# A change to a kernel

A Trainium2 kernel in Tile for eight cores. Each change is traced through the code before it is run; then its result is given, and at the end why.

## The inputs

From the reference program:

~~~python
kernel_name = 'mk_seq_postln_d1_jaxref_r8_56b916'
_drawn_inputs = setup_float32
def setup_float32(seed: int=0):
    np.random.seed(seed)
    _w = jnp.asarray
    def _L0_attn_setup():
        import jax, jax.numpy as jnp
        import numpy as np
        D_MODEL = 256
        N_QUERY = 4
        N_HEAD = 8
        D_HEAD = D_MODEL // (N_QUERY * N_HEAD)
        D_KV = D_HEAD * N_HEAD
        BATCH, SEQ = (2, 256)
        key = jax.random.key(0)
        ks = jax.random.split(key, 5)
        w_scale = 1.0 / np.sqrt(D_MODEL).astype(np.float32)
        x = jax.random.normal(ks[0], (BATCH, SEQ, D_MODEL), jnp.float32)
        Wq = jax.random.normal(ks[1], (D_MODEL, D_MODEL), jnp.float32) * w_scale
        Wk = jax.random.normal(ks[2], (D_KV, D_MODEL), jnp.float32) * w_scale
        Wv = jax.random.normal(ks[3], (D_KV, D_MODEL), jnp.float32) * w_scale
        memory = jax.random.normal(ks[4], (D_KV, D_KV), jnp.float32) * 0.02
        memory_norm = jnp.ones((D_KV, 1), jnp.float32)
        memory_weight = jnp.ones((1,), jnp.float32)
        return dict(x=x, Wq=Wq, Wk=Wk, Wv=Wv, memory=memory, memory_norm=memory_norm, memory_weight=memory_weight)
    _L0_attn_in = _L0_attn_setup()
    def _L0_ffn_setup():
        import jax, jax.numpy as jnp
        import numpy as np
        D_MODEL = 256
        D_EXPERT = 1024
        EPS = 1e-08
        def ternary_quant(w):
            scale = jnp.mean(jnp.abs(w)) + EPS
            q = jnp.clip(jnp.round(w / scale), -1.0, 1.0) * scale
            return w + jax.lax.stop_gradient(q - w)
        key = jax.random.key(0)
        k_x, k_up, k_gate, k_down = jax.random.split(key, 4)
        std_in = 1.0 / np.sqrt(D_MODEL)
        std_exp = 1.0 / np.sqrt(D_EXPERT)
        return {'x': jax.random.normal(k_x, (4, 256, D_MODEL), dtype=jnp.float32), 'W_up': jax.random.normal(k_up, (D_EXPERT, D_MODEL), dtype=jnp.float32) * std_in, 'W_gate': jax.random.normal(k_gate, (D_EXPERT, D_MODEL), dtype=jnp.float32) * std_in, 'W_down': jax.random.normal(k_down, (D_MODEL, D_EXPERT), dtype=jnp.float32) * std_exp}
    _L0_ffn_in = _L0_ffn_setup()
    _d = {'L0_attn_x': _L0_attn_in['x'], 'L0_attn_Wq': _L0_attn_in['Wq'], 'L0_attn_Wk': _L0_attn_in['Wk'], 'L0_attn_Wv': _L0_attn_in['Wv'], 'L0_attn_memory': _L0_attn_in['memory'], 'L0_attn_memory_norm': _L0_attn_in['memory_norm'], 'L0_attn_memory_weight': _L0_attn_in['memory_weight'], 'L0_ffn_W_up': _L0_ffn_in['W_up'], 'L0_ffn_W_gate': _L0_ffn_in['W_gate'], 'L0_ffn_W_down': _L0_ffn_in['W_down']}
    _x0 = _d['L0_attn_x']
    _d['L0_attn_x'] = jax.random.normal(jax.random.fold_in(jax.random.key(0), 1), (2, 1024, 256), dtype=_x0.dtype)
    del _x0
    return _d
def setup_float32(seed=0):
    import zlib
    import numpy as np
    out = dict(_drawn_inputs(seed))
    spreads = {'L0_attn_memory_norm': (1.0, 0.2)}
    factors = {}
    for name, (base, spread) in spreads.items():
        noise = np.random.default_rng([zlib.crc32(name.encode()), seed]).standard_normal(out[name].shape)
        drawn = base * np.exp(spread * noise) if base else spread * noise
        out[name] = jnp.asarray(drawn.astype(out[name].dtype))
    for name, factor in factors.items():
        out[name] = (out[name] * factor).astype(out[name].dtype)
    return out
def setup_inputs():
    return {k: jnp.asarray(v).astype(jnp.bfloat16) for k, v in setup_float32(0).items()}
~~~

## The kernel

This version passes the check below.

~~~python
import concourse.bass as bass
import concourse.tile as tile
from concourse import mybir
from concourse.libnrt import (
    PhysicalAddress,
    get_dma_mask_from_physical,
    logical_to_physical_core_id,
)
from concourse.masks import make_identity
FP32 = mybir.dt.float32
BF16 = mybir.dt.bfloat16
I32 = mybir.dt.int32
ALU = mybir.AluOpType
AF = mybir.ActivationFunctionType
AX = mybir.AxisListType
ENG = mybir.EngineType
NH, NQ, DH, D, T, E = 8, 4, 8, 256, 1024, 1024
SCALE = float(DH) ** -0.5
def input_shard_spec():
    return {"L0_attn_x": ("core_a", None, None)}
def compute(nc, tc, ins, yall, cp, wp, ppool, ps_o, ps_m):
    x = ins["L0_attn_x"]
    wq, wk, wv = ins["L0_attn_Wq"], ins["L0_attn_Wk"], ins["L0_attn_Wv"]
    mem, mnorm, mweight = ins["L0_attn_memory"], ins["L0_attn_memory_norm"], ins["L0_attn_memory_weight"]
    wup, wgate, wdown = ins["L0_ffn_W_up"], ins["L0_ffn_W_gate"], ins["L0_ffn_W_down"]
    V, S, P, G, SP = nc.vector, nc.scalar, nc.tensor, nc.gpsimd, nc.sync
    xs = cp.tile([128, 4, 2, D], BF16, name="xs")
    wqs = cp.tile([128, 2, D], BF16, name="wqs")
    wks = cp.tile([64, D], BF16, name="wks")
    wvs = cp.tile([64, D], BF16, name="wvs")
    mem2b = cp.tile([128, 2, 65], BF16, name="mem2b")
    mw = cp.tile([128, 1], BF16, name="mw")
    ident = cp.tile([128, 128], BF16, name="ident")
    wqp = cp.tile([128, 2, NQ, 2, 128], BF16, name="wqp")
    wkp = cp.tile([128, 2, 2, 128], BF16, name="wkp")
    va = cp.tile([128, 8, NH, DH + 1], BF16, name="va")
    ones = cp.tile([128, 128], FP32, name="ones")
    wut = cp.tile([128, 2, E], BF16, name="wut")
    wgt = cp.tile([128, 2, E], BF16, name="wgt")
    wdt = cp.tile([128, 8, D], BF16, name="wdt")
    S.dma_start(out=wqs[:], in_=wq[:, :].rearrange("(o p) d -> p o d", p=128))
    S.dma_start(out=wks[:], in_=wk[:, :])
    S.preload_act_table(AF.Exp)
    wz = cp.tile([128, 128], BF16, name="wz")
    V.memset(wz[:].bitcast(I32), 0)
    V.memset(wqp[:].bitcast(I32), 0)
    make_identity(nc, ident[:])
    G.memset(wkp[:], 0.0)
    G.dma_start(out=wvs[:], in_=wv[:, :])
    G.memset(va[:, :, :, DH : DH + 1], 1.0)
    G.memset(ones[:], 1.0)
    G.dma_start(out=mw[:], in_=mweight[None, :].to_broadcast([128, 1]))
    mem2 = cp.tile([128, 2, 65], FP32, name="mem2")
    G.memset(mem2b[:], 0.0)
    for o in range(2):
        G.dma_start(out=mem2b[o * 64 : o * 64 + 64, o, 0:64], in_=mem[:, :])
        G.dma_start(out=mem2b[o * 64 : o * 64 + 64, o, 64:65], in_=mnorm[:, :])
    G.tensor_copy(mem2[:], mem2b[:])
    j = SP.partition_id() & 3
    for c in range(4):
        off = ((j + c) & 3) * 256
        SP.dma_start(
            out=xs[:, c, :, :],
            in_=x[0, bass.ds(off, 256), :].rearrange("(t p) d -> p t d", p=128),
        )
    SP.dma_start_transpose(out=wut[:], in_=wup[:, :])
    SP.dma_start_transpose(out=wgt[:], in_=wgate[:, :])
    SP.dma_start_transpose(out=wdt[:], in_=wdown[:, :])
    wvt = cp.tile([128, 2, 64], BF16, name="wvt")
    xt = cp.tile([128, 8, 2, 128], BF16, name="xt")
    kp = cp.tile([128, 2, T], BF16, name="kp")
    qp = cp.tile([128, 2, 2, NQ, 128], BF16, name="qp")
    hpool = tc.tile_pool(name="ps_h", bufs=1, space=bass.MemoryType.PSUM)
    ps_h = hpool.__enter__()
    hb = [ps_h.tile([128, 512], FP32, name="hb%d" % n) for n in range(6)]
    ho = ps_o.tile([128, 512], FP32, name="ho", tag="o")
    wqT = [hb[n][:, 0:128].bitcast(BF16) for n in (0, 1)]
    xT = [hb[n][:, 0:128].bitcast(BF16).rearrange("p (dh t) -> p dh t", dh=2) for n in (2, 3)]
    q0 = [hb[n][:, 0:256] for n in (4, 5)]
    k0 = [hb[n][:, 128:256] for n in (0, 3)]
    wkT = ho[:, 0:64].bitcast(BF16).rearrange("p (dh q) -> p dh q", dh=2)
    hm = ps_m.tile([128, 512], FP32, name="m", tag="m")
    def warm_head(n):
        for _ in range(n):
            P.matmul(hm[:, 0:128], wz[:], wz[:], start=True, stop=True)
    warm_head(19)
    for dh in range(2):
        for o in range(2):
            P.transpose(
                wqT[dh][:, o * 128 : (o + 1) * 128], wqs[:, o, dh * 128 : (dh + 1) * 128], ident[:]
            )
    wqp_v = wqp[:].rearrange("p dh q g (r i) -> p dh (q g r) i", r=4)
    V.tensor_copy(wqp_v[:, 0, :, 0:8], wqT[0].rearrange("p (n i) -> p n i", i=8))
    S.copy(wqp_v[:, 1, :, 0:8], wqT[1].rearrange("p (n i) -> p n i", i=8))
    wqc = cp.tile([128, 2, D], BF16, name="wqc")
    G.tensor_copy(wqc[:].rearrange("p dh (n i) -> p dh n i", i=8), wqp_v[:, :, :, 0:8])
    for dh in range(2):
        P.transpose(wkT[:, dh, :], wks[:, dh * 128 : (dh + 1) * 128], ident[0:64, 0:64])
    V.tensor_copy(
        wkp[:].rearrange("p dh g (r i) -> p (dh g r) i", r=4)[:, :, 0:8],
        wkT.rearrange("p dh (n i) -> p (dh n) i", i=8),
    )
    warm_head(4)
    def x_transpose(dst, c, t):
        for dh in range(2):
            P.transpose(dst[:, dh, :], xs[:, c, t, dh * 128 : (dh + 1) * 128], ident[:])
    def k_proj(dst, g, lo, n):
        for dh in range(2):
            P.matmul(
                dst.rearrange("p (t s) -> p t s", t=n),
                wkp[:, dh, g, :],
                xt[:, lo : lo + n, dh, :],
                start=dh == 0,
                stop=dh == 1,
            )
    def q_proj(dst, g, b, qs=range(NQ)):
        for k, q in enumerate(qs):
            for dh in range(2):
                P.matmul(
                    dst[:, k * 128 : (k + 1) * 128],
                    wqp[:, dh, q, g, :],
                    xt[:, b, dh, :],
                    start=dh == 0,
                    stop=dh == 1,
                )
    def v_proj(dst, c):
        for t in range(2):
            for dh in range(2):
                P.matmul(
                    dst[:, t * 64 : (t + 1) * 64],
                    xt[:, c * 2 + t, dh, :],
                    wvt[:, dh, :],
                    start=dh == 0,
                    stop=dh == 1,
                )
    def v_evac(src, c):
        V.tensor_copy(
            va[:, 2 * c : 2 * c + 2, :, 0:8], src.rearrange("p (t h i) -> p t h i", t=2, h=NH)
        )
    x_transpose(xT[0], 0, 0)
    x_transpose(xT[1], 0, 1)
    S.copy(xt[:, 0], xT[0])
    V.tensor_copy(xt[:, 1], xT[1])
    warm_head(4)
    k_proj(k0[0], 0, 0, 1)
    q_proj(q0[0], 0, 0, (0, 1))
    V.tensor_copy(kp[:, 0, 0:128], k0[0])
    q_proj(q0[1], 0, 0, (2, 3))
    k_proj(k0[1], 0, 1, 1)
    V.tensor_copy(qp[:, 0, 0, 0:2, :], q0[0].rearrange("p (q s) -> p q s", q=2))
    S.copy(qp[:, 0, 0, 2:4, :], q0[1].rearrange("p (q s) -> p q s", q=2))
    V.tensor_copy(kp[:, 0, 128:256], k0[1])
    hpool.__exit__(None, None, None)
    order = [
        (t, h) for c in range(4) for g in range(2) for t in (2 * c, 2 * c + 1) for h in range(4 * g, 4 * g + 4)
    ]
    units = [(0, t, h) for t, h in order]
    units += [(1, t, h) for t in range(8) for h in range(4)]
    left = {4: 0, 5: 0, 6: 0, 7: 0}
    for hs in ((4, 5, 6), (7, 4, 5), (6, 7, 4), (5, 6, 7), (4, 5, 6), (7, 4, 5), (4, 6, 7), (4, 5, 6)) + (
        (4, 5, 7),
        (5, 6, 7),
        (6, 7),
    ):
        for h in hs:
            units.append((1, left[h], h))
            left[h] += 1
    groups = [units[u : u + 3] for u in range(0, len(units), 3)]
    NG = len(groups)
    sc, pts, ops = {}, {}, {}
    spool = tc.tile_pool(name="ps_s", bufs=2, space=bass.MemoryType.PSUM, reuse_waits="tile")
    ps_s = spool.__enter__()
    def scores(i):
        sc[i] = ps_s.tile([128, 1536], FP32, name="sps", tag="s")
        for k, (b, t, h) in enumerate(groups[i]):
            g, r = h // 4, h % 4
            P.matmul(
                sc[i][:, k * 512 : (k + 1) * 512],
                kp[32 * r : 32 * r + 32, g, t * 128 : (t + 1) * 128],
                qp[32 * r : 32 * r + 32, g, b, :, :],
                start=True,
                stop=True,
            )
    def expo(i):
        n = len(groups[i]) * 512
        pts[i] = ppool.tile([128, 1536], BF16, name="pt")
        S.activation(pts[i][:, 0:n], sc[i][:, 0:n], AF.Exp, scale=SCALE)
    def pv(i, only=None):
        for k, (b, t, h) in enumerate(groups[i]):
            if only is not None and b != only:
                continue
            first = b not in ops
            if first:
                ops[b] = ps_o.tile([128, 512], FP32, name="ops", tag="o")
            for q in range(NQ):
                o = (h * NQ + q) * (DH + 1)
                P.matmul(
                    ops[b][:, o : o + DH + 1],
                    pts[i][:, k * 512 + q * 128 : k * 512 + (q + 1) * 128],
                    va[:, t, h, :],
                    start=first and q == 0,
                    stop=t == 7,
                    skip_group_check=True,
                )
    scores(0)
    m = ps_m.tile([128, 512], FP32, name="m", tag="m")
    k_proj(m[:, 0:256], 1, 0, 2)
    V.tensor_copy(kp[:, 1, 0:256], m[:, 0:256])
    scores(1)
    for n, pool in ((0, ps_o), (1, ps_m)):
        q1 = pool.tile([128, 512], FP32, name="q1", tag="o" if n == 0 else "m")
        q_proj(q1, 1, 0, (2 * n, 2 * n + 1))
        V.tensor_copy(
            qp[:, 1, 0, 2 * n : 2 * n + 2, :], q1[:, 0:256].rearrange("p (q s) -> p q s", q=2)
        )
    slots = {i: [] for i in range(NG)}
    def xchunk(c, vc, wv_too=False):
        mm = ps_m.tile([128, 512], FP32, name="m", tag="m")
        xTc = mm[:, 0:256].bitcast(BF16).rearrange("p (t dh s) -> p t dh s", t=2, dh=2)
        wvT = mm[:, 384:448].bitcast(BF16).rearrange("p (dh q) -> p dh q", dh=2)
        if vc is not None:
            v_proj(mm[:, 256:384], vc)
        if wv_too:
            for dh in range(2):
                P.transpose(wvT[:, dh, :], wvs[:, dh * 128 : (dh + 1) * 128], ident[0:64, 0:64])
        if c is not None:
            for t in range(2):
                x_transpose(xTc[:, t], c, t)
            V.tensor_copy(xt[:, 2 * c : 2 * c + 2], xTc)
        if wv_too:
            V.tensor_copy(wvt[:], wvT)
        if vc is not None:
            v_evac(mm[:, 256:384], vc)
    def kchunk(c, g, vc=None):
        mm = ps_m.tile([128, 512], FP32, name="m", tag="m")
        if vc is not None:
            v_proj(mm[:, 256:384], vc)
        k_proj(mm[:, 0:256], g, 2 * c, 2)
        if vc is not None:
            v_evac(mm[:, 256:384], vc)
        V.tensor_copy(kp[:, g, c * 256 : (c + 1) * 256], mm[:, 0:256])
    slots[0].append(lambda: xchunk(1, None, True))
    slots[1].append(lambda: kchunk(1, 0, 0))
    slots[2].append(lambda: kchunk(1, 1))
    slots[4].append(lambda: xchunk(2, 1))
    slots[5].append(lambda: kchunk(2, 0))
    slots[6].append(lambda: kchunk(2, 1))
    slots[8].append(lambda: xchunk(3, 2))
    slots[9].append(lambda: kchunk(3, 0))
    slots[10].append(lambda: kchunk(3, 1, 3))
    def qb(g):
        mm = ps_m.tile([128, 512], FP32, name="m", tag="m")
        q_proj(mm, g, 1)
        V.tensor_copy(qp[:, g, 1, :, :], mm[:].rearrange("p (q s) -> p q s", q=NQ))
    slots[13].append(lambda: qb(0))
    slots[14].append(lambda: qb(1))
    sg = cp.tile([128, 2, 256], FP32, name="sg")
    qe = cp.tile([128, 2, 256], FP32, name="qe")
    base = cp.tile([128, 2, D], FP32, name="base")
    wmix = cp.tile([128, 1], FP32, name="wmix")
    wcmp = cp.tile([128, 1], FP32, name="wcmp")
    held = {}
    def qc():
        mm = ps_m.tile([128, 512], FP32, name="m", tag="m")
        held["qc"] = mm
        for o in range(2):
            for dh in range(2):
                P.matmul(
                    mm[:, o * 256 : (o + 1) * 256].rearrange("p (t s) -> p t s", t=2),
                    wqc[:, dh, o * 128 : (o + 1) * 128],
                    xt[:, 0:2, dh, :],
                    start=dh == 0,
                    stop=dh == 1,
                )
    def elu():
        mm = held["qc"][:].rearrange("p (o s) -> p o s", o=2)
        th = cp.tile([128, 1], FP32, name="th")
        S.activation(th[:], mw[:], AF.Tanh, scale=0.5)
        S.activation(qe[:], mm, AF.Exp)
        V.tensor_scalar(wmix[:], th[:], 0.5, 0.5, ALU.mult, ALU.add)
        V.tensor_scalar(wcmp[:], th[:], -0.5, 0.5, ALU.mult, ALU.add)
        V.tensor_scalar(qe[:], qe[:], 1.0, -1.0, ALU.min, ALU.add)
        V.scalar_tensor_tensor(sg[:], mm, 0.0, qe[:], ALU.max, ALU.add)
    def amem_half(b, o):
        if o == 0:
            held["am"] = ps_m.tile([128, 512], FP32, name="m", tag="m")
        P.matmul(
            held["am"][:, o * 130 : (o + 1) * 130],
            sg[:, o, b * 128 : (b + 1) * 128],
            mem2[:].rearrange("p o f -> p (o f)"),
            start=True,
            stop=True,
        )
    def amem(b):
        amem_half(b, 1)
        av = held["am"][:, 0:260].rearrange("p (q f) -> p q f", q=NQ)
        rd = wp.tile([128, NQ], FP32, name="rd")
        V.reciprocal(rd[:], av[:, :, 64])
        V.tensor_scalar(rd[:], rd[:], wmix[:], None, ALU.mult)
        bv = base[:, b, :].rearrange("p (h q i) -> p q h i", h=NH, q=NQ)
        V.tensor_tensor(
            bv,
            av[:, :, 0:64].rearrange("p q (h i) -> p q h i", h=NH),
            rd[:].unsqueeze(2).unsqueeze(3).to_broadcast([128, NQ, NH, DH]),
            ALU.mult,
        )
        V.tensor_tensor(bv, bv, xs[:, 0, b, :].rearrange("p (q h i) -> p q h i", q=NQ, h=NH), ALU.add)
    slots[15].append(qc)
    slots[17].append(elu)
    for b in range(2):
        slots[18 + 2 * b].append(lambda b=b: amem_half(b, 0))
        slots[19 + 2 * b].append(lambda b=b: amem(b))
    red = cp.tile([128, 12], FP32, name="red")
    scl = cp.tile([128, 3], FP32, name="scl")
    thr = cp.tile([128, 3], FP32, name="thr")
    nthr = cp.tile([128, 3], FP32, name="nthr")
    hsu = cp.tile([128, 1], FP32, name="hsu")
    call = cp.tile([128, 1], FP32, name="call")
    sgd = cp.tile([128, 1], FP32, name="sgd")
    wts = (wut, wgt, wdt)
    tu = cp.tile([128, 2, E], BF16, name="tu")
    tg = cp.tile([128, 2, E], BF16, name="tg")
    td = cp.tile([128, 8, D], BF16, name="td")
    terns = (tu, tg, td)
    def flat(t):
        return t[:].rearrange("p a b -> p (a b)")
    def abs_piece(k, i):
        V.tensor_reduce(
            red[:, k * 4 + i : k * 4 + i + 1],
            flat(wts[k])[:, i * 512 : (i + 1) * 512],
            AX.X,
            ALU.add,
            apply_absolute_value=True,
        )
    for n, s0 in enumerate((3, 3, 4, 5, 6, 7, 7, 8, 9, 10, 11, 11)):
        slots[s0].append(lambda n=n: abs_piece(n // 4, n % 4))
    def scales():
        mm = ps_m.tile([128, 512], FP32, name="m", tag="m")
        P.matmul(mm[:, 0:12], ones[:], red[:], start=True, stop=True)
        V.tensor_reduce(scl[:], mm[:, 0:12].rearrange("p (k i) -> p k i", k=3), AX.X, ALU.add)
        V.tensor_scalar(scl[:], scl[:], 1.0 / (D * E), 1e-8, ALU.mult, ALU.add)
        V.tensor_scalar(thr[:], scl[:], 0.5, None, ALU.mult)
        V.tensor_scalar(nthr[:], scl[:], -0.5, None, ALU.mult)
        V.tensor_copy(hsu[:], thr[:, 0:1])
        V.tensor_tensor(sgd[:], scl[:, 1:2], scl[:, 2:3], ALU.mult)
        V.tensor_tensor(call[:], sgd[:], hsu[:], ALU.mult)
    def ternary(k, i):
        n = wts[k].shape[1] if k < 2 else 4
        if k < 2:
            w, o = wts[k][:, :, i * 512 : (i + 1) * 512], terns[k][:, :, i * 512 : (i + 1) * 512]
        else:
            w, o = wts[k][:, i * 4 : (i + 1) * 4, :], terns[k][:, i * 4 : (i + 1) * 4, :]
        neg = wp.tile([128, 1024], BF16, name="neg")
        nv = neg[:].rearrange("p (a b) -> p a b", a=n)
        V.tensor_scalar(nv, w, nthr[:, k : k + 1], None, ALU.is_lt)
        V.tensor_scalar(o, w, thr[:, k : k + 1], None, ALU.is_gt)
        V.tensor_tensor(o, o, nv, ALU.subtract)
    slots[12].append(scales)
    for s0, k, i in ((13, 0, 0), (15, 1, 0), (16, 0, 1), (20, 1, 1), (28, 2, 0), (30, 2, 1)):
        slots[s0].append(lambda k=k, i=i: ternary(k, i))
    eps = cp.tile([128, 1], FP32, name="eps")
    G.memset(eps[:], 1e-5)
    def rstd_act(st, tag, meanwhile=None):
        ag = wp.tile([128, 2], FP32, name="ag" + tag)
        v = wp.tile([128, 1], FP32, name="v" + tag)
        r = wp.tile([128, 1], FP32, name="yc" + tag)
        V.bn_aggr(ag[:], st)
        S.activation(v[:], ag[:, 1:2], AF.Sqrt, bias=eps[:])
        if meanwhile is not None:
            meanwhile()
        V.reciprocal(r[:], v[:])
        return ag, r
    def rstd(st, tag):
        ag = wp.tile([128, 2], FP32, name="ag" + tag)
        v = wp.tile([128, 1], FP32, name="v" + tag)
        w = wp.tile([128, 1], FP32, name="w" + tag)
        y0 = wp.tile([128, 1], FP32, name="ya" + tag)
        y1 = wp.tile([128, 1], FP32, name="yb" + tag)
        y2 = wp.tile([128, 1], FP32, name="yc" + tag)
        a0 = wp.tile([128, 1], FP32, name="aa" + tag)
        a1 = wp.tile([128, 1], FP32, name="ab" + tag)
        V.bn_aggr(ag[:], st)
        V.tensor_scalar(v[:], ag[:, 1:2], 1e-5, None, ALU.add)
        V.tensor_scalar(
            y0[:].bitcast(I32), v[:].bitcast(I32), -0.5, float(0x5F3759DF), ALU.mult, ALU.add
        )
        V.tensor_scalar(w[:], v[:], 0.0625, None, ALU.mult)
        V.scalar_tensor_tensor(a0[:], y0[:], v[:], y0[:], ALU.mult, ALU.mult)
        V.scalar_tensor_tensor(y1[:], a0[:], -3.0, y0[:], ALU.add, ALU.mult)
        V.scalar_tensor_tensor(a1[:], y1[:], w[:], y1[:], ALU.mult, ALU.mult)
        V.scalar_tensor_tensor(y2[:], a1[:], -0.75, y1[:], ALU.add, ALU.mult)
        return ag, y2
    rec_all = cp.tile([128, 2, NQ * NH], FP32, name="rec_all")
    class Tail:
        def __init__(self, b, silu=False):
            self.t = {}
            self.silu = silu
            self.dps = None
            self.rstd = rstd_act if silu else rstd
            self.xr = None
            self.rec, self.base, self.y = rec_all[:, b, :], base[:, b, :], yall[:, b, :]
        def norm1_part(self, o, h0=0, h1=NH, st0=0):
            if self.xr is None:
                self.xr = wp.tile([128, D], FP32, name="xr")
                self.st = wp.tile([128, 18], FP32, name="sta")
                self.c = 0
            lo, hi, m = h0 * NQ, h1 * NQ, (h1 - h0) * NQ
            rec = self.rec[:, lo:hi]
            ov = o.rearrange("p (n e) -> p n e", e=DH + 1)[:, lo:hi, :]
            xr = self.xr[:, lo * DH : hi * DH]
            V.reciprocal(rec, ov[:, :, DH])
            V.scalar_tensor_tensor(
                xr.rearrange("p (n i) -> p n i", i=DH),
                ov[:, :, 0:DH],
                wcmp[:],
                rec.unsqueeze(2).to_broadcast([128, m, DH]),
                ALU.mult,
                ALU.mult,
            )
            V.tensor_tensor(xr, xr, self.base[:, lo * DH : hi * DH], ALU.add)
            if st0 is not None:
                xs0 = self.xr[:, st0 * NQ * DH : hi * DH]
                V.bn_stats(self.st[:, 6 * self.c : 6 * self.c + 6], xs0)
                self.c += 1
        def norm1_apply(self, d):
            V.tensor_scalar(
                d.rearrange("p (q h i) -> p h q i", q=NQ, h=NH),
                self.xr[:].rearrange("p (h q i) -> p h q i", q=NQ, h=NH),
                self.ag[:, 0:1],
                self.r[:],
                ALU.subtract,
                ALU.mult,
            )
        def norm1_b(self, *meanwhile):
            self.ag, self.r = self.rstd(self.st[:, 0 : 6 * self.c], "a", *meanwhile)
            self.x1b = wp.tile([128, D], BF16, name="x1b")
            self.norm1_apply(self.x1b[:])
        def norm1_x(self):
            self.x1 = wp.tile([128, D], FP32, name="x1")
            self.norm1_apply(self.x1[:])
        def trans(self):
            tps = ps_m.tile([128, 512], FP32, name="m", tag="m")
            tv = tps[:, 0:128].bitcast(BF16)
            for dh in range(2):
                P.transpose(
                    tv[:, dh * 128 : (dh + 1) * 128], self.x1b[:, dh * 128 : (dh + 1) * 128], ident[:]
                )
            self.x1t = wp.tile([128, 2, 128], BF16, name="x1t")
            V.tensor_copy(self.x1t[:], tv.rearrange("p (a s) -> p a s", a=2))
            self.hid = wp.tile([128, 8, 128], BF16, name="hid")
            return tps
        def up(self, e0, n):
            f = ps_m.tile([128, 512], FP32, name="m", tag="m")
            u, g = f[:, 0 : n * 128], f[:, 256 : 256 + n * 128]
            self.up_part(tu, e0, n, u)
            self.up_part(tg, e0, n, g)
            self.t[e0] = (u, g)
        def up_part(self, w, e0, n, dst):
            for k in range(n):
                for dh in range(2):
                    P.matmul(
                        dst[:, k * 128 : (k + 1) * 128],
                        w[:, dh, (e0 + k) * 128 : (e0 + k + 1) * 128],
                        self.x1t[:, dh, :],
                        start=dh == 0,
                        stop=dh == 1,
                    )
        def act(self, e0, n=2):
            u, g = self.t[e0]
            t = wp.tile([128, 512], FP32, name="t", bufs=4)
            tv = t[:, 0 : n * 128]
            if self.silu:
                S.activation(tv, u, AF.Silu, scale=scl[:, 0:1])
            else:
                S.activation(tv, u, AF.Tanh, scale=hsu[:])
                V.scalar_tensor_tensor(tv, tv, 1.0, u, ALU.add, ALU.mult)
            V.tensor_tensor(
                self.hid[:, e0 : e0 + n, :].rearrange("p a s -> p (a s)"), tv, g, ALU.mult
            )
        def down(self, ks):
            if 0 in ks and self.dps is None:
                self.dps = ps_m.tile([128, 512], FP32, name="m", tag="m")
            for k in ks:
                P.matmul(
                    self.dps[:, 0:256], self.hid[:, k, :], td[:, k, :], start=k == 0, stop=k == 7
                )
        def norm2(self):
            z = wp.tile([128, D], FP32, name="z")
            V.scalar_tensor_tensor(
                z[:], self.dps[:, 0:256], (sgd if self.silu else call)[:], self.x1[:], ALU.mult, ALU.add
            )
            st = wp.tile([128, 6], FP32, name="stb")
            V.bn_stats(st[:], z[:])
            ag, r = self.rstd(st[:], "b")
            V.tensor_scalar(self.y, z[:], ag[:, 0:1], r[:], ALU.subtract, ALU.mult)
    ta, tb = Tail(0), Tail(1, silu=True)
    def warm(n):
        mm = ps_m.tile([128, 512], FP32, name="m", tag="m")
        for _ in range(n):
            P.matmul(mm[:], tu[:, 0, 0:128], tu[:, 0, 0:512], start=True, stop=True)
    slots[26].append(lambda: check0(ta.trans()))
    for n in range(4):
        slots[27 + 2 * n].append(lambda n=n: ta.up(2 * n, 2))
        slots[28 + 2 * n].insert(0, lambda n=n: ta.act(2 * n))
        slots[35 + n].append(lambda n=n: ta.down((2 * n, 2 * n + 1)))
    slots[38].append(ta.norm2)
    ok = cp.tile([128, 2 * NQ * NH], FP32, name="ok")
    flag, flag0 = (cp.tile([1, 1], I32, name=n) for n in ("flag", "flag0"))
    def safe_rows(b):
        low = wp.tile([128, NQ * NH], FP32, name="low")
        o = ok[:, b * NQ * NH : (b + 1) * NQ * NH]
        G.tensor_scalar(low[:], rec_all[:, b, :], 1e20, None, ALU.is_le)
        G.tensor_scalar(o, rec_all[:, b, :], 1e-20, None, ALU.is_ge)
        G.tensor_tensor(o, o, low[:], ALU.mult)
    def count(n, ns):
        P.matmul(ns[0:1, 0:n], ones[:, 0:1], ok[:, 0:n], start=True, stop=True)
    def total(n, dst, ns):
        with nc.allow_low_precision(reason="integer counts, exact"):
            V.tensor_reduce(dst[:], ns[0:1, 0:n], AX.X, ALU.add)
    def check0(tps):
        safe_rows(0)
        count(32, tps[:, 256:512])
        total(32, flag0, tps[:, 256:512])
    yield
    for i in range(NG):
        expo(i)
        if i + 2 < NG:
            scores(i + 2)
        for f in slots[i]:
            f()
        if 2 <= i <= 16:
            pv(i - 2)
        if i == 22:
            pv(21, only=0)
            ta.norm1_part(ops[0][:, 0:288])
            ta.norm1_b()
            ta.norm1_x()
        elif 16 <= i <= NG - 3:
            if i == 23:
                pv(21, only=1)
            pv(i - 1)
        if i == NG - 2:
            pv(i - 1)
        if i == NG - 1:
            pv(i - 1)
            tb.norm1_part(ops[1][:, 0:288], 5, 6, 4)
            pv(i)
        if i == 36:
            tb.norm1_part(ops[1][:, 0:288], 0, 4)
        if i == NG - 2:
            tb.norm1_part(ops[1][:, 0:288], 4, 5, None)
        if i == 40:
            yield nc.values_load(flag0[0:1, 0:1], engines=(ENG.Pool,), min_val=0, max_val=4096)
    def recompute(ps_f):
        kf = cp.tile([8, NH, T], BF16, name="kf")
        qf = cp.tile([8, NH, 2, NQ * 128], BF16, name="qf")
        kv = kf[:].rearrange("p (g r) t -> p g r t", g=2)
        qv = qf[:].rearrange("p (g r) b s -> p g r b s", g=2)
        for r in range(4):
            rows = slice(32 * r, 32 * r + 8)
            SP.dma_start(out=kv[:, :, r, :], in_=kp[rows, :, :])
            SP.dma_start(out=qv[:, :, r, :, :], in_=qp[rows].rearrange("p g b q s -> p g b (q s)"))
        kfl = kf[:].rearrange("p h t -> p (h t)")
        qfl = qf[:].rearrange("p h b s -> p (h b s)")
        vfl = va[:].rearrange("p t h e -> p t (h e)")
        with tc.For_i(0, 2) as b:
            osb = cp.tile([128, NQ * NH * (DH + 1)], FP32, name="osb")
            with tc.For_i(0, NH) as h:
                for q in range(NQ):
                    sp = ps_f.tile([128, 1024], FP32, name="sp")
                    for n in range(2):
                        P.matmul(
                            sp[:, n * 512 : (n + 1) * 512],
                            qfl[:, bass.ds(h * 1024 + b * 512 + q * 128, 128)],
                            kfl[:, bass.ds(h * 1024 + n * 512, 512)],
                            start=True,
                            stop=True,
                        )
                    mx = wp.tile([128, 1], FP32, name="fmx")
                    V.tensor_reduce(mx[:], sp[:], AX.X, ALU.max)
                    V.tensor_scalar(mx[:], mx[:], -SCALE, None, ALU.mult)
                    pr = wp.tile([128, 1024], BF16, name="fpr")
                    S.activation(pr[:], sp[:], AF.Exp, scale=SCALE, bias=mx[:])
                    tp = ps_f.tile([128, 1024], BF16, name="tp")
                    for t in range(8):
                        ts = slice(t * 128, (t + 1) * 128)
                        P.transpose(tp[:, ts], pr[:, ts], ident[:])
                    pT = wp.tile([128, 1024], BF16, name="fpT")
                    V.tensor_copy(pT[:], tp[:])
                    po = ps_f.tile([128, 512], FP32, name="po")
                    for t in range(8):
                        P.matmul(
                            po[:, 0 : DH + 1],
                            pT[:, t * 128 : (t + 1) * 128],
                            vfl[:, t, bass.ds(h * (DH + 1), DH + 1)],
                            start=t == 0,
                            stop=t == 7,
                        )
                    V.tensor_copy(
                        osb[:, bass.ds(h * NQ * (DH + 1) + q * (DH + 1), DH + 1)], po[:, 0 : DH + 1]
                    )
            tl = Tail(0)
            tl.base = base[:].rearrange("p b d -> p (b d)")[:, bass.ds(b * D, D)]
            tl.y = yall[:].rearrange("p b d -> p (b d)")[:, bass.ds(b * D, D)]
            tl.norm1_part(osb[:])
            tl.norm1_b()
            tl.norm1_x()
            tl.trans()
            for e0 in range(0, 8, 2):
                tl.up(e0, 2)
                tl.act(e0)
            tl.down(range(8))
            tl.norm2()
        for name in ("xr", "ag", "r", "x1b"):
            V.tensor_copy(getattr(tb, name)[:], getattr(tl, name)[:])
    spool.__exit__(None, None, None)
    S.preload_act_table_set("sqrt_and_others")
    tb.norm1_part(ops[1][:, 0:288], 6, 8, 6)
    safe_rows(1)
    warm(3)
    nsafe = ps_m.tile([128, 512], FP32, name="m", tag="m")
    count(64, nsafe)
    tb.norm1_b(lambda: total(64, flag, nsafe))
    S.preload_act_table_set("silu_and_others")
    warm(3)
    nok = nc.values_load(flag[0:1, 0:1], min_val=0, max_val=8192)
    with tc.If(nok < 8192, preferred_fallthrough_block=False):
        with tc.tile_pool(name="ps_f", bufs=1, space=bass.MemoryType.PSUM) as ps_f:
            recompute(ps_f)
    tpool = tc.tile_pool(name="ps_t", bufs=1, space=bass.MemoryType.PSUM, reuse_waits="tile")
    ps_t = tpool.__enter__()
    tb.trans()
    tb.norm1_x()
    tb.dps = ps_o.tile([128, 512], FP32, name="fo", tag="o")
    f = [ps_t.tile([128, 512], FP32, name="f%d" % n) for n in range(6)]
    for k, (e0, n) in enumerate(((0, 2), (2, 4), (6, 2))):
        tb.up_part(tu, e0, n, f[2 * k])
        if k == 1:
            tb.up_part(tg, 0, 2, f[1])
    tb.up_part(tg, 2, 4, f[3])
    tb.up_part(tg, 6, 2, f[5])
    for k, (e0, n) in enumerate(((0, 2), (2, 4), (6, 2))):
        tb.t[e0] = (f[2 * k][:, 0 : n * 128], f[2 * k + 1][:, 0 : n * 128])
        tb.act(e0, n)
        tb.down(range(e0, e0 + n))
    S.preload_act_table_set("sqrt_and_others")
    tb.norm2()
    tpool.__exit__(None, None, None)
def kernel(tc, ins, outs):
    nc = tc.nc
    out = outs[0]
    with (
        tc.tile_pool(name="const", bufs=1) as cp,
        tc.tile_pool(name="work", bufs=2) as wp,
        tc.tile_pool(name="pp", bufs=5) as ppool,
        tc.tile_pool(name="ps_o", bufs=1, space=bass.MemoryType.PSUM) as ps_o,
        tc.tile_pool(name="ps_m", bufs=1, space=bass.MemoryType.PSUM) as ps_m,
    ):
        recv = cp.tile([128, 2, 8, D], BF16, name="recv")
        yall = cp.tile([128, 2, D], BF16, name="yall")
        out_v = out[:, :, :].flatten_outer_dims().rearrange("(r b p) d -> p b r d", b=2, p=128)
        with (
            tc.manual_schedule(engines={ENG.PE, ENG.Activation, ENG.DVE, ENG.Pool, ENG.SP}),
        ):
            stages = compute(nc, tc, ins, yall, cp, wp, ppool, ps_o, ps_m)
            next(stages)
            with tc.collective(replica_groups=[list(range(8))], shared_outs=[recv[:]], sems=2) as cc:
                nok0 = next(stages)
                gather(tc, cc, 0, nok0, nc, out_v, recv, yall)
                for _ in stages:
                    pass
                gather(tc, cc, 1, nok0, nc, out_v, recv, yall)
def gather(tc, cc, b, nok0, nc, out_v, recv, yall):
    for arm in tc.SwitchCoreId([ENG.Pool, ENG.SP] + ([ENG.Activation] if b else [])):
        node = arm.pa.node_id
        rank = arm.logical % 8
        root = logical_to_physical_core_id(arm.logical - rank, node, trn_type="TRN2")
        if rank == 0:
            if b == 0:
                cc.wait_entry_barrier(synchronizes=[recv[:]])
            else:
                for bb in (1, 0):
                    nc.scalar.dma_start(out=out_v[:, bb, 0, :], in_=yall[:, bb, :])
            total = 0
            for rr in range(1, 8):
                src = logical_to_physical_core_id(arm.logical + rr, node, trn_type="TRN2")
                total += bin(get_dma_mask_from_physical(src, root)).count("1")
            cc.wait_inc(cc.sems[b], total, acquire=[recv[:, b]])
            nc.sync.dma_start(out=out_v[:, b, 1:8, :], in_=recv[:, b, 1:8, :])
        else:
            me = arm.pa.phys
            pa = PhysicalAddress.from_phys(root, node_id=node)
            def send(bb):
                cc.remote_dma(
                    recv[:, bb, rank, :],
                    yall[:, bb, :],
                    remote_sem=cc.sems[bb],
                    pid=pa.pnc,
                    routing_id=pa.rid,
                    dma_engine_mask=get_dma_mask_from_physical(me, root),
                )
            if b == 0:
                with tc.If(nok0 >= 4096):
                    send(0)
                cc.rebase()
            else:
                send(1)
                with tc.If(nok0 < 4096):
                    send(0)
~~~

## The check

Each version is built for the chip and then run in the instruction-level simulator with its race detector on. The run must end, and the outputs must be finite and agree with the reference within bounds. A version can fail by a data race, a semaphore race, a deadlock, NaN or inf, wrong values, a read of memory that it has not written, or a refusal by the build. The simulator fills memory that was never written with NaN and refuses most reads of bytes that still belong to an earlier tile. Tile gives a tile its slot at its first write; tiles of one tag take their slots in the order in which the code first writes them, while other ready work may be reordered; a deadlock over slots is found when the kernel is built.

## Change 1, to the kernel above

~~~diff
--- before.py
+++ after.py
@@ -252,7 +252,7 @@
         mm = ps_m.tile([128, 512], FP32, name="m", tag="m")
         q_proj(mm, g, 1)
         V.tensor_copy(qp[:, g, 1, :, :], mm[:].rearrange("p (q s) -> p q s", q=NQ))
-    slots[13].append(lambda: qb(0))
+    slots[12].append(lambda: qb(0))
     slots[14].append(lambda: qb(1))
     sg = cp.tile([128, 2, 256], FP32, name="sg")
     qe = cp.tile([128, 2, 256], FP32, name="qe")
@@ -260,18 +260,17 @@
     wmix = cp.tile([128, 1], FP32, name="wmix")
     wcmp = cp.tile([128, 1], FP32, name="wcmp")
     held = {}
-    def qc():
-        mm = ps_m.tile([128, 512], FP32, name="m", tag="m")
-        held["qc"] = mm
-        for o in range(2):
-            for dh in range(2):
-                P.matmul(
-                    mm[:, o * 256 : (o + 1) * 256].rearrange("p (t s) -> p t s", t=2),
-                    wqc[:, dh, o * 128 : (o + 1) * 128],
-                    xt[:, 0:2, dh, :],
-                    start=dh == 0,
-                    stop=dh == 1,
-                )
+    def qc(o):
+        if o == 0:
+            held["qc"] = ps_m.tile([128, 512], FP32, name="m", tag="m")
+        for dh in range(2):
+            P.matmul(
+                held["qc"][:, o * 256 : (o + 1) * 256].rearrange("p (t s) -> p t s", t=2),
+                wqc[:, dh, o * 128 : (o + 1) * 128],
+                xt[:, 0:2, dh, :],
+                start=dh == 0,
+                stop=dh == 1,
+            )
     def elu():
         mm = held["qc"][:].rearrange("p (o s) -> p o s", o=2)
         th = cp.tile([128, 1], FP32, name="th")
@@ -305,11 +304,12 @@
             ALU.mult,
         )
         V.tensor_tensor(bv, bv, xs[:, 0, b, :].rearrange("p (q h i) -> p q h i", q=NQ, h=NH), ALU.add)
-    slots[15].append(qc)
-    slots[17].append(elu)
+    slots[15].append(lambda: qc(0))
+    slots[16].append(lambda: qc(1))
+    slots[18].append(elu)
     for b in range(2):
-        slots[18 + 2 * b].append(lambda b=b: amem_half(b, 0))
-        slots[19 + 2 * b].append(lambda b=b: amem(b))
+        slots[19 + 2 * b].append(lambda b=b: amem_half(b, 0))
+        slots[20 + 2 * b].append(lambda b=b: amem(b))
     red = cp.tile([128, 12], FP32, name="red")
     scl = cp.tile([128, 3], FP32, name="scl")
     thr = cp.tile([128, 3], FP32, name="thr")
@@ -355,31 +355,22 @@
         V.tensor_scalar(nv, w, nthr[:, k : k + 1], None, ALU.is_lt)
         V.tensor_scalar(o, w, thr[:, k : k + 1], None, ALU.is_gt)
         V.tensor_tensor(o, o, nv, ALU.subtract)
-    slots[12].append(scales)
-    for s0, k, i in ((13, 0, 0), (15, 1, 0), (16, 0, 1), (20, 1, 1), (28, 2, 0), (30, 2, 1)):
+    slots[13].append(scales)
+    for s0, k, i in ((13, 0, 0), (15, 1, 0), (16, 0, 1), (17, 1, 1), (19, 2, 0), (28, 2, 1)):
         slots[s0].append(lambda k=k, i=i: ternary(k, i))
     eps = cp.tile([128, 1], FP32, name="eps")
     G.memset(eps[:], 1e-5)
-    def rstd_act(st, tag, meanwhile=None):
-        ag = wp.tile([128, 2], FP32, name="ag" + tag)
+    def sqrt_act(ag, tag):
         v = wp.tile([128, 1], FP32, name="v" + tag)
-        r = wp.tile([128, 1], FP32, name="yc" + tag)
-        V.bn_aggr(ag[:], st)
         S.activation(v[:], ag[:, 1:2], AF.Sqrt, bias=eps[:])
-        if meanwhile is not None:
-            meanwhile()
-        V.reciprocal(r[:], v[:])
-        return ag, r
-    def rstd(st, tag):
-        ag = wp.tile([128, 2], FP32, name="ag" + tag)
+        return v
+    def rstd(ag, r, tag):
         v = wp.tile([128, 1], FP32, name="v" + tag)
         w = wp.tile([128, 1], FP32, name="w" + tag)
         y0 = wp.tile([128, 1], FP32, name="ya" + tag)
         y1 = wp.tile([128, 1], FP32, name="yb" + tag)
-        y2 = wp.tile([128, 1], FP32, name="yc" + tag)
         a0 = wp.tile([128, 1], FP32, name="aa" + tag)
         a1 = wp.tile([128, 1], FP32, name="ab" + tag)
-        V.bn_aggr(ag[:], st)
         V.tensor_scalar(v[:], ag[:, 1:2], 1e-5, None, ALU.add)
         V.tensor_scalar(
             y0[:].bitcast(I32), v[:].bitcast(I32), -0.5, float(0x5F3759DF), ALU.mult, ALU.add
@@ -388,16 +379,18 @@
         V.scalar_tensor_tensor(a0[:], y0[:], v[:], y0[:], ALU.mult, ALU.mult)
         V.scalar_tensor_tensor(y1[:], a0[:], -3.0, y0[:], ALU.add, ALU.mult)
         V.scalar_tensor_tensor(a1[:], y1[:], w[:], y1[:], ALU.mult, ALU.mult)
-        V.scalar_tensor_tensor(y2[:], a1[:], -0.75, y1[:], ALU.add, ALU.mult)
-        return ag, y2
+        V.scalar_tensor_tensor(r, a1[:], -0.75, y1[:], ALU.add, ALU.mult)
     rec_all = cp.tile([128, 2, NQ * NH], FP32, name="rec_all")
+    zs = cp.tile([128, 2, D], FP32, name="zs")
+    ags = cp.tile([128, 2, 2], FP32, name="ags")
+    rs = cp.tile([128, 2], FP32, name="rs")
     class Tail:
         def __init__(self, b, silu=False):
             self.t = {}
             self.silu = silu
             self.dps = None
-            self.rstd = rstd_act if silu else rstd
             self.xr = None
+            self.z, self.ag2, self.r2 = zs[:, b, :], ags[:, b, :], rs[:, b : b + 1]
             self.rec, self.base, self.y = rec_all[:, b, :], base[:, b, :], yall[:, b, :]
         def norm1_part(self, o, h0=0, h1=NH, st0=0):
             if self.xr is None:
@@ -431,8 +424,16 @@
                 ALU.subtract,
                 ALU.mult,
             )
-        def norm1_b(self, *meanwhile):
-            self.ag, self.r = self.rstd(self.st[:, 0 : 6 * self.c], "a", *meanwhile)
+        def norm1_b(self, meanwhile=None):
+            self.ag = wp.tile([128, 2], FP32, name="aga")
+            self.r = wp.tile([128, 1], FP32, name="yca")
+            V.bn_aggr(self.ag[:], self.st[:, 0 : 6 * self.c])
+            if self.silu:
+                v = sqrt_act(self.ag[:], "a")
+                meanwhile()
+                V.reciprocal(self.r[:], v[:])
+            else:
+                rstd(self.ag[:], self.r[:], "a")
             self.x1b = wp.tile([128, D], BF16, name="x1b")
             self.norm1_apply(self.x1b[:])
         def norm1_x(self):
@@ -484,28 +485,28 @@
                 P.matmul(
                     self.dps[:, 0:256], self.hid[:, k, :], td[:, k, :], start=k == 0, stop=k == 7
                 )
-        def norm2(self):
-            z = wp.tile([128, D], FP32, name="z")
+        def norm2_stats(self):
             V.scalar_tensor_tensor(
-                z[:], self.dps[:, 0:256], (sgd if self.silu else call)[:], self.x1[:], ALU.mult, ALU.add
-            )
-            st = wp.tile([128, 6], FP32, name="stb")
-            V.bn_stats(st[:], z[:])
-            ag, r = self.rstd(st[:], "b")
-            V.tensor_scalar(self.y, z[:], ag[:, 0:1], r[:], ALU.subtract, ALU.mult)
+                self.z, self.dps[:, 0:256], (sgd if self.silu else call)[:], self.x1[:], ALU.mult, ALU.add
+            )
+            self.st2 = wp.tile([128, 6], FP32, name="stb")
+            V.bn_stats(self.st2[:], self.z)
+        def norm2_apply(self):
+            V.tensor_scalar(self.y, self.z, self.ag2[:, 0:1], self.r2, ALU.subtract, ALU.mult)
     ta, tb = Tail(0), Tail(1, silu=True)
     def warm(n):
         mm = ps_m.tile([128, 512], FP32, name="m", tag="m")
         for _ in range(n):
             P.matmul(mm[:], tu[:, 0, 0:128], tu[:, 0, 0:512], start=True, stop=True)
-    slots[26].append(lambda: check0(ta.trans()))
+    slots[26].append(ta.trans)
     for n in range(4):
         slots[27 + 2 * n].append(lambda n=n: ta.up(2 * n, 2))
-        slots[28 + 2 * n].insert(0, lambda n=n: ta.act(2 * n))
-        slots[35 + n].append(lambda n=n: ta.down((2 * n, 2 * n + 1)))
-    slots[38].append(ta.norm2)
+        slots[29 + 2 * n].insert(0, lambda n=n: ta.act(2 * n))
+        slots[36 + n].append(lambda n=n: ta.down((2 * n, 2 * n + 1)))
+    slots[39].append(ta.norm2_stats)
+    slots[39].append(lambda: V.bn_aggr(ta.ag2, ta.st2[:]))
     ok = cp.tile([128, 2 * NQ * NH], FP32, name="ok")
-    flag, flag0 = (cp.tile([1, 1], I32, name=n) for n in ("flag", "flag0"))
+    flag = cp.tile([1, 1], I32, name="flag")
     def safe_rows(b):
         low = wp.tile([128, NQ * NH], FP32, name="low")
         o = ok[:, b * NQ * NH : (b + 1) * NQ * NH]
@@ -517,24 +518,15 @@
     def total(n, dst, ns):
         with nc.allow_low_precision(reason="integer counts, exact"):
             V.tensor_reduce(dst[:], ns[0:1, 0:n], AX.X, ALU.add)
-    def check0(tps):
-        safe_rows(0)
-        count(32, tps[:, 256:512])
-        total(32, flag0, tps[:, 256:512])
     yield
     for i in range(NG):
         expo(i)
         if i + 2 < NG:
             scores(i + 2)
-        for f in slots[i]:
-            f()
         if 2 <= i <= 16:
             pv(i - 2)
         if i == 22:
             pv(21, only=0)
-            ta.norm1_part(ops[0][:, 0:288])
-            ta.norm1_b()
-            ta.norm1_x()
         elif 16 <= i <= NG - 3:
             if i == 23:
                 pv(21, only=1)
@@ -545,12 +537,16 @@
             pv(i - 1)
             tb.norm1_part(ops[1][:, 0:288], 5, 6, 4)
             pv(i)
+        for f in slots[i]:
+            f()
+        if i == 22:
+            ta.norm1_part(ops[0][:, 0:288])
+            ta.norm1_b()
+            ta.norm1_x()
         if i == 36:
             tb.norm1_part(ops[1][:, 0:288], 0, 4)
         if i == NG - 2:
             tb.norm1_part(ops[1][:, 0:288], 4, 5, None)
-        if i == 40:
-            yield nc.values_load(flag0[0:1, 0:1], engines=(ENG.Pool,), min_val=0, max_val=4096)
     def recompute(ps_f):
         kf = cp.tile([8, NH, T], BF16, name="kf")
         qf = cp.tile([8, NH, 2, NQ * 128], BF16, name="qf")
@@ -601,7 +597,9 @@
                     )
             tl = Tail(0)
             tl.base = base[:].rearrange("p b d -> p (b d)")[:, bass.ds(b * D, D)]
-            tl.y = yall[:].rearrange("p b d -> p (b d)")[:, bass.ds(b * D, D)]
+            tl.z = zs[:].rearrange("p b d -> p (b d)")[:, bass.ds(b * D, D)]
+            tl.ag2 = ags[:].rearrange("p b d -> p (b d)")[:, bass.ds(b * 2, 2)]
+            tl.r2 = rs[:, bass.ds(b, 1)]
             tl.norm1_part(osb[:])
             tl.norm1_b()
             tl.norm1_x()
@@ -610,7 +608,9 @@
                 tl.up(e0, 2)
                 tl.act(e0)
             tl.down(range(8))
-            tl.norm2()
+            tl.norm2_stats()
+            V.bn_aggr(tl.ag2, tl.st2[:])
+            rstd(tl.ag2, tl.r2, "b")
         for name in ("xr", "ag", "r", "x1b"):
             V.tensor_copy(getattr(tb, name)[:], getattr(tl, name)[:])
     spool.__exit__(None, None, None)
@@ -621,6 +621,8 @@
     nsafe = ps_m.tile([128, 512], FP32, name="m", tag="m")
     count(64, nsafe)
     tb.norm1_b(lambda: total(64, flag, nsafe))
+    va_ = sqrt_act(ta.ag2, "b")
+    V.reciprocal(ta.r2, va_[:])
     S.preload_act_table_set("silu_and_others")
     warm(3)
     nok = nc.values_load(flag[0:1, 0:1], min_val=0, max_val=8192)
@@ -631,6 +633,8 @@
     ps_t = tpool.__enter__()
     tb.trans()
     tb.norm1_x()
+    ta.norm2_apply()
+    yield
     tb.dps = ps_o.tile([128, 512], FP32, name="fo", tag="o")
     f = [ps_t.tile([128, 512], FP32, name="f%d" % n) for n in range(6)]
     for k, (e0, n) in enumerate(((0, 2), (2, 4), (6, 2))):
@@ -644,7 +648,10 @@
         tb.act(e0, n)
         tb.down(range(e0, e0 + n))
     S.preload_act_table_set("sqrt_and_others")
-    tb.norm2()
+    tb.norm2_stats()
+    V.bn_aggr(tb.ag2, tb.st2[:])
+    V.reciprocal(tb.r2, sqrt_act(tb.ag2, "b")[:])
+    tb.norm2_apply()
     tpool.__exit__(None, None, None)
 def kernel(tc, ins, outs):
     nc = tc.nc
@@ -665,12 +672,12 @@
             stages = compute(nc, tc, ins, yall, cp, wp, ppool, ps_o, ps_m)
             next(stages)
             with tc.collective(replica_groups=[list(range(8))], shared_outs=[recv[:]], sems=2) as cc:
-                nok0 = next(stages)
-                gather(tc, cc, 0, nok0, nc, out_v, recv, yall)
+                next(stages)
+                gather(tc, cc, 0, nc, out_v, recv, yall)
                 for _ in stages:
                     pass
-                gather(tc, cc, 1, nok0, nc, out_v, recv, yall)
-def gather(tc, cc, b, nok0, nc, out_v, recv, yall):
+                gather(tc, cc, 1, nc, out_v, recv, yall)
+def gather(tc, cc, b, nc, out_v, recv, yall):
     for arm in tc.SwitchCoreId([ENG.Pool, ENG.SP] + ([ENG.Activation] if b else [])):
         node = arm.pa.node_id
         rank = arm.logical % 8
@@ -690,20 +697,11 @@
         else:
             me = arm.pa.phys
             pa = PhysicalAddress.from_phys(root, node_id=node)
-            def send(bb):
-                cc.remote_dma(
-                    recv[:, bb, rank, :],
-                    yall[:, bb, :],
-                    remote_sem=cc.sems[bb],
-                    pid=pa.pnc,
-                    routing_id=pa.rid,
-                    dma_engine_mask=get_dma_mask_from_physical(me, root),
-                )
-            if b == 0:
-                with tc.If(nok0 >= 4096):
-                    send(0)
-                cc.rebase()
-            else:
-                send(1)
-                with tc.If(nok0 < 4096):
-                    send(0)
+            cc.remote_dma(
+                recv[:, b, rank, :],
+                yall[:, b, :],
+                remote_sem=cc.sems[b],
+                pid=pa.pnc,
+                routing_id=pa.rid,
+                dma_engine_mask=get_dma_mask_from_physical(me, root),
+            )
~~~

### Trace

1. Hunks, in order:
- `qb(0)` moves from slot 12's successor, 13, to slot 12 (tag "m", `qp[:,0,1]`).
- `qc` is split into `qc(0)` and `qc(1)` at slots 15 and 16, with `elu` at 18 (one "m" tile held across slots).
- `amem_half`/`amem` move to slots 19 to 22 (tag "m", `base`).
- `scales` moves from 12 to 13. Ternary pieces (1,1), (2,0) move to 17, 19, and (2,1) to 28.
- `rstd_act` becomes `sqrt_act`, and `rstd` writes into a given `r`. New const tiles are `zs`, `ags`, `rs`.
- `norm1_b` inlines `bn_aggr`. `norm2` is split into `norm2_stats` and `norm2_apply`.
- Slot 26 becomes plain `ta.trans`. `act`, `down` and `norm2_stats` each move one slot later. `flag0` goes.
- `check0` is deleted, with its `safe_rows(0)`, `count(32, ...)` and `total(32, flag0, ...)`.
- `pv` is placed before the slots loop, and `ta.norm1_part` after it. The yield at i == 40 goes.
- `recompute` writes `zs`, `ags`, `rs` through dynamic slices.
- The tail computes `ta.r2`, applies `ta.norm2_apply()`, then yields.
- `gather` loses `nok0`, both `tc.If` arms and `cc.rebase()`.

2. Tag "m" has one slot (`bufs=1`). Does the held `qc` tile block anybody? First write is in slot 15 by `qc(0)`. Slot 16 holds `qc(1)` and `ternary(0, 1)`, slot 17 `ternary(1, 1)`, slot 18 `elu`, which is the last reader. The ternaries take no PSUM. Slot 19, `amem_half(0, 0)`, takes the next tile; 20 finishes it; 21 and 22 do b = 1. The two halves of `qc` are sequential groups in disjoint columns, each complete before the next starts, so the zero region does no harm. No cycle of waits here.

3. Does moving `pv` ahead of the slots read `va` too early? Writes: chunk 0 in slot 1, chunk 1 in slot 4, chunk 2 in slot 8, chunk 3 in slot 10. Each chunk is 16 units of b = 0. `pv(0)` runs at i = 2, after slot 1. Group 5 (units 15 to 17) is the first with chunk 1 and runs at i = 7, after 4. Group 10 (units 30 to 32) runs at i = 12, after 8. Group 16 (unit 48) runs at i = 17, after 10. All writers precede in the code.

4. `qp[:, g, 1]`: `qb(0)` at 12, `qb(1)` at 14. There are 128 units, so NG = 43. The first b = 1 unit is 64, in group 21, whose scores are issued at i = 19. Both writes come earlier.

5. At i = 22: `pv(21, only=0)`, then slot 22 `amem(1)`, then `ta.norm1_part(ops[0])`. It needs `base[:, 0]` from slot 20 and `wcmp` from slot 18. `ops[1]` takes the single "o" slot at i = 23, in `pv(21, only=1)`, after those reads in code order. The read of `base[:, 0]` is covered.

6. `scales` at 13 needs all twelve `red` columns; the last two `abs_piece` calls are in slot 11. In slot 13 `scales` is appended before `ternary(0, 0)`, so `thr` and `nthr` exist. `tu`, `tg` are complete at 17 and used from 27; `td` is complete at 28 and used from 36.

7. First token's feed-forward: `up(0, 2)` at 27, `act(0)` inserted at the front of 29, then `up(2, 2)` at 29. The list continues to `up(6, 2)` at 33 and `act(6)` at 35. `down` starts at 36 with its own "m" tile and ends in slot 39, where `norm2_stats` and `bn_aggr` follow in the list. The next "m" tile is `warm(3)` after the loop. The slot sequence never needs a tile still awaited later.

8. New operands: `zs[:, b, :]`, `ags[:, b, :]`, `rs[:, b:b+1]` are SBUF FP32 tiles, written before use: `self.z` in `norm2_stats`, `ta.ag2` by `bn_aggr` in slot 39, `ta.r2` by `V.reciprocal(ta.r2, va_[:])`. `ta.norm2_apply()` reads all three afterwards. If the recompute arm runs it rewrites the same bytes for both b; b = 1 is then rewritten by `tb`. The new tiles take about 2 KiB per partition, as the dropped `z` did, so no sum is needed.

9. `norm1_b` calls `meanwhile()` only where `self.silu`, and `tb.norm1_b(lambda: total(64, flag, nsafe))` supplies it. `ta` and `tl` take the `rstd` arm. The Python names resolve.

10. Collective: the second `next(stages)` now stops after `ta.norm2_apply()`, so `gather(0)` sends a finished `yall[:, 0]`. Each non-root rank sends once per b on `cc.sems[b]`, as `total` counts, and no conditional arm needs the removed `cc.rebase()`. Rank 0 still runs `cc.wait_entry_barrier`. `nok0` has no remaining user.

11. The removed block `check0` held three effects. `flag0` and its count have no reader left. What of `safe_rows(0)`? Its write was `G.tensor_scalar(o, rec_all[:, b, :], 1e-20, None, ALU.is_ge)` with `o = ok[:, b * NQ * NH : (b + 1) * NQ * NH]`, that is `ok[:, 0:32]`. Does another line write those bytes? The tail's call is `safe_rows(1)`, which writes `ok[:, 32:64]` only. Hunk numbering around it (old line 610 to new 608, then old 621 to new 621, a shift made up by the hunk's own two lines and no more) leaves no hidden insertion. No memset of `ok` exists.

12. Is `ok[:, 0:32]` read? The tail still runs `count(64, nsafe)`: `P.matmul(ns[0:1, 0:n], ones[:, 0:1], ok[:, 0:n], ...)` with n = 64. It runs unconditionally on every core, before `nok` is loaded. `ok` is a `bufs=1` const tile whose columns 0 to 31 nobody has written, so the operand is unwritten SBUF, filled with NaN. Were that read let through, the matmul would put NaN in `nsafe[0, 0:32]`, which `total(64, flag, nsafe)` reads for the flag that decides `tc.If(nok < 8192)`.

13. Ranking: steps 2 to 10 leave no earlier build or slot fault. The read in step 12 is certain on every schedule. The forecast is a failure at the `count(64, nsafe)` matmul, which reads the never-written half of `ok`; NaN is the second label for the same event.

Verdict before the run: it reads memory that it has not written, or goes out of bounds (chance of passing: 4 in 100).

### Result

The version read memory that it had not written, or went out of bounds.

~~~text
concourse.bass_interp.WorkerFailure: Worker process crashed during simulation: 1 (exit code 1), 2 (exit code 1), 3 (exit code 1), 4 (exit code 1), 5 (exit code 1), 6 (exit code 1), 7 (exit code 1), 8 (exit code 1)
Worker 1 raised RuntimeError: Attempt to read data for sbuf tensor ok_282 (id: 49) accessed memory that's partially uninitialized
(The other workers' errors are in this exception's `raised`, and on stderr.)
~~~

## Trying a fix

Step 12 of the trace found this fault: the message's `ok_282` is `ok`, and worker 1's partially uninitialized read is `count(64, nsafe)` over `ok[:, 0:64]`, whose columns 0 to 31 lost their writer with `check0`. A repair must supply `safe_rows(0)` again, after `ta.norm1_part` at i == 22.

~~~diff
--- before.py
+++ after.py
@@ -500,4 +500,5 @@
             P.matmul(mm[:], tu[:, 0, 0:128], tu[:, 0, 0:512], start=True, stop=True)
     slots[26].append(ta.trans)
+    slots[26].append(lambda: safe_rows(0))
     for n in range(4):
         slots[27 + 2 * n].append(lambda n=n: ta.up(2 * n, 2))
~~~

`rec_all[:, 0, :]` is complete at i == 22, so slot 26 fills `ok[:, 0:32]` and the tail's `safe_rows(1)` fills the rest before `count(64, nsafe)`. The call takes no PSUM tile and only a second `low`, for which "work" has two slots. `flag0` and its early branch stay gone. The remaining risk is a fault that this read hid, in the unconditional send or in the tail through `zs`, `ags` and `rs`; steps 8 and 10 found none there. Chance of passing: 88 in 100.

The patched version passed the check.

The pass confirms that the read of unwritten bytes is gone and that no other fault stopped the run; the patched version was not run on a chip. The patch cures the fault and adds no needless order: `flag0`, its count and the early branch stay removed, so it gives up no part of the change. By the code, a call beside `safe_rows(1)` in the tail would serve as well.

## Why change 1 failed

The deciding rule, that a version can fail by a read of memory that it has not written, is stated by the check and applied by the message. Before the change, `check0` in slot 26 called `safe_rows(0)` and so filled the first half of `ok` long before the tail's count; `ok` has no memset to stand in for it.

By the code a chip would be harmed too: leftover bytes in `ok` would be summed into `flag`, so `nok < 8192` would no longer report whether the rows of b = 0 are safe, and a needed recompute could be skipped or a needless one run (not run).

The trace in hindsight. Steps 11 and 12 decided it, and both hold: a deleted writer and a reader that kept its full width. The pass of the patched version agrees with steps 2 to 10, which found no earlier slot or build fault.

Step 7 holds on recount. The loop appends to `slots[36 + n]` for n = 0 to 3, so slot 39 ends `down`, and `slots[39].append(ta.norm2_stats)` comes after that loop.

To carry over. When a change deletes a helper that bundled several effects, list every buffer it wrote and look for a later reader, here a full-width `count(64, ...)` over a tile whose other half alone is still written.
